# A change to a kernel

A Trainium2 kernel in raw Bass. Each change is traced through the code before it is run; then its result is given, and at the end why.

## The inputs

From the reference program:

~~~python
kernel_name = 'mk_decoder_postln_d1_seqx_r8_0b9aef'
~~~

The reference program's inputs, by name, type and shape:

~~~text
x: float32 [16, 256, 128]
ctx_1024: float32 [16, 1601, 128]
L0_attn_Wr: float32 [128, 128]
L0_attn_Wk: float32 [128, 128]
L0_attn_Wv: float32 [128, 128]
L0_attn_Wo: float32 [128, 128]
L0_attn_decay: float32 [128]
L0_attn_ln_w: float32 [128]
L0_xattn_Wq: float32 [128, 1024]
L0_xattn_bq: float32 [1024]
L0_xattn_Wk: float32 [128, 1024]
L0_xattn_bk: float32 [1024]
L0_xattn_Wv: float32 [128, 1024]
L0_xattn_bv: float32 [1024]
L0_xattn_Wo: float32 [1024, 128]
L0_xattn_bo: float32 [128]
L0_ffn_Wr: float32 [128, 8]
L0_ffn_W1: float32 [8, 128, 512]
L0_ffn_W2: float32 [8, 512, 128]
~~~

## The kernel

This version passes the check below. Parts that the changes do not touch are left out, as marked.

~~~python
from contextlib import ExitStack
import concourse.bass as bass
from concourse import mybir
P = 128
F32 = mybir.dt.float32
F32R = mybir.dt.float32r
I32 = mybir.dt.int32
ALU = mybir.AluOpType
ACT = mybir.ActivationFunctionType
AX = mybir.AxisListType
HELD = 1
HELD_EXP = 4
class Chain:
    def __init__(self, eng, sem):
        self.eng, self.sem, self.base, self.steps = eng, sem, 0, 0
    def __call__(self, instruction):
        instruction.then_inc(self.sem, 1)
        self.steps += 1
        self.eng.wait_ge(self.sem, self.base + self.steps)
    def enter(self, turn, per_turn):
        self.start = self.base + self.steps
        self.base, self.steps, self.per_turn = self.start + turn * per_turn, 0, per_turn
    def leave(self, turns):
        assert self.steps == self.per_turn, (self.steps, self.per_turn)
        self.base, self.steps = self.start + turns * self.per_turn, 0
def decoder_layer(nc, x, ctx, Wr, Wk, Wv, Wo, decay, ln_w, xWq, xbq, xWk, xbk, xWv, xbv, xWo, xbo,
                  fWr, fW1, fW2, out):
    B, T, D = x.shape
    KEYS = ctx.shape[1]
    AD = xWq.shape[1]
    DH = 64
    H = AD // DH
    NJ = H // 2
    QT = T // P
    KT = -(-KEYS // P)
    KREM = KEYS - (KT - 1) * P
    NT = B * QT
    E = fWr.shape[1]
    F = fW1.shape[2]
    FC = F // P
    CAP = max(-(-B * T // E), 1)
    ST = CAP // P
    SLOTS = E * CAP
    AB = B // 2
    ATILES = 2 * QT
    AN = 2 * T
    SCALE = DH ** -0.5
    NG = NT // 4
    assert D == P and QT == 2 and H == 16 and CAP % P == 0 and B % 2 == 0 and ATILES == 4
    CH = (KEYS - 1) // 4
    assert 4 * CH + 1 == KEYS and CH % 2 == 0
    KEY0 = [0, CH, 2 * CH, 3 * CH]
    WID = [CH, CH, CH + 2, CH + 2]
    KPAD = KEYS + 1
    PART = [0, CH, 2 * CH, 3 * CH + 1, KEYS]
    xe_dram = nc.dram_tensor("slots_in", [SLOTS, D], F32, kind="Internal").ap()
    ye_dram = nc.dram_tensor("slots_out", [SLOTS + 1, D], F32, kind="Internal").ap()
    with ExitStack() as stack:
        def sb(name, shape, dt=F32):
            return stack.enter_context(nc.sbuf_tensor(name, shape, dt))
        def sem(name):
            return stack.enter_context(nc.semaphore(name))
        ps = stack.enter_context(nc.psum_tensor("ps", [P, 8, 512], F32))
# ... lines 64 to 100 left out
        x1T_all = sb("x1T_all", [P, B * T])
        r_all = sb("r_all", [P, B * NJ + 1, 2 * QT])
        prob_T = sb("prob_T", [P, 2, KT, T])
        region = prob_T[:, :, :, :].rearrange("p h k t -> p (h k t)")
        xT, th, ksb, y, ysq, t2 = (region[:, n * AN:(n + 1) * AN] for n in range(6))
        t1 = region[:, NT * P:NT * P + AN] if NT * P > 6 * AN else region[:, 6 * AN:7 * AN]
# ... lines 107 to 118 left out
        pad = sb("pad", [P, 4])
        ctx_raw = sb("ctx_raw", [P, KT, P])
        ctx_f = sb("ctx_f", [P, KEYS])
        ctx_hi = sb("ctx_hi", [P, KPAD], F32R)
# ... lines 123 to 128 left out
        q_lo = sb("q_lo", [P, 2, T], F32R)
        r_cur = sb("r_cur", [P, 1, 2 * QT])
        prob = sb("prob", [P, 2, KT * P])
        v_pair = sb("v_pair", [P, KT, P])
        mx = sb("mx", [P, 2, 4])
        nmx = sb("nmx", [P, 2])
# ... lines 135 to 137 left out
        rden = sb("rden", [P, 4])
        rspread = sb("rspread", [P, QT, P])
        rdT = sb("rdT", [P, QT, P])
        x2_rows = sb("x2_rows", [P, QT, P])
        heads_T = sb("heads_T", [P, NJ, T])
        logit = sb("logit", [P, NT, E])
# ... lines 144 to 226 left out
        rden_ok = sem("rden_ok")
        pv_ok = sem("pv_ok")
        rdT_ok = sem("rdT_ok")
        norm_ok = sem("norm_ok")
        y_ps = sem("y_ps")
        y_read = sem("y_read")
# ... lines 233 to 260 left out
        RING = (4, 5, 7)
        NRB = len(RING)
        K_CHUNKS = [list(range(4 * c, min(4 * c + 4, KT))) for c in range(-(-KT // 4))]
        NC = len(K_CHUNKS)
        assert NC == 4
        CHUNKS = ([("v", 0, c) for c in range(NC)] + [("t", 0, c) for c in range(NC - 1)] + [("q", 0, 0)] +
                  [("t", 0, NC - 1)] + [("t", u, c) for u in (1, 2, 3) for c in range(NC)])
        NRING = len(CHUNKS)
        assert NRING % NRB == 0
        AT = {key: i for i, key in enumerate(CHUNKS)}
        BY_ACT = {("v", 0): 1, ("t", 0): 1, ("t", 1): 2, ("t", 2): 2, ("t", 3): 2}
        OWNER = ["query" if kind == "q" else "act" if c < BY_ACT[kind, u] else "dve" for kind, u, c in CHUNKS]
        RING_ACT = OWNER.count("act")
        RING_DVE = OWNER.count("dve")
        RING_FULL = RING_ACT + RING_DVE
        def filled(i):
            return i + 1 - OWNER[:i + 1].count("query")
        QBANK = RING[AT[("q", 0, 0)] % NRB]
        def emptied(i):
            return OWNER[:i + 1].count("act"), OWNER[:i + 1].count("dve")
        C_IN = ctx.rearrange("b k d -> (b k) d")
        block = stack.enter_context(nc.Block())
        @block.sync
        def _(sp):
            for held in (f_out, g_out,):
                sp.sem_inc(held, HELD)
            def load(dst, src, loaded=weights_in):
                sp.dma_start(dst, src).then_inc(loaded, 16)
# ... lines 289 to 306 left out
            def load_tokens(i, dst, loaded):
                sp.dma_start(dst[:, :, :], x[bass.ds(i * 2, 2)].rearrange(
                    "b (t p) d -> p (b t) d", p=P)).then_inc(loaded, 16)
# ... lines 310 to 317 left out
            def load_context(b):
                sp.dma_start(ctx_raw[:, 0:KT - 1, :], C_IN[bass.ds(b * KEYS, (KT - 1) * P)].rearrange(
                    "(t p) d -> p t d", p=P)).then_inc(ctx_in, 16)
                sp.dma_start(ctx_raw[0:KREM, KT - 1, :],
                             C_IN[bass.ds(b * KEYS + (KT - 1) * P, KREM)]).then_inc(ctx_in, 16)
            load_context(0)
            with sp.Fori(1, B) as b:
                sp.wait_ge(ctx_tr, b * NC + HELD)
                load_context(b)
            sp.wait_ge(ctx_tr, B * NC + HELD)
            load_context(0)
            def load_weights(i, s):
                sp.dma_start(w1_sb[:, s, :], fW1[bass.ds(i * 2 + s, 1)].rearrange(
                    "o d f -> (o d) f")).then_inc(f_in[s], 16)
                sp.dma_start(w2_sb[:, s, :, :], fW2[bass.ds(i * 2 + s, 1)].rearrange(
                    "o (c p) d -> p (o c) d", p=P)).then_inc(f_in[s], 16)
            def load_slots(i, s):
                sp.dma_start(xe[:, s, :, :], xe_dram[bass.ds(i * (2 * CAP) + s * CAP, CAP)].rearrange(
                    "(t p) d -> p t d", p=P)).then_inc(f_in[s], 16)
            def store_outputs(i, s):
                sp.wait_ge(f_y_sb, i * 2 + s + 1 + HELD)
                sp.dma_start(ye_dram[bass.ds(i * (2 * CAP) + s * CAP, CAP)].rearrange(
                    "(t p) d -> p t d", p=P), ye[:, s, :, :]).then_inc(f_out, 16)
# ... lines 341 to 360 left out
        def _(pool):
# ... lines 362 to 375 left out
            nc.gpsimd.memset(wk_T[:, :, :, :], 0.0).then_inc(zero_parts, 1)
            own(nc.gpsimd.memset(v_pair[:, KT - 1, :], 0.0))
            own(nc.gpsimd.memset(prob[:, 0, :], 0.0))
            nc.gpsimd.memset(prob[:, 1, :], 0.0).then_inc(masks_ready, 1)
            pool.wait_ge(masks_ready, 4)
            def power(dst, src, ready, count, done):
                pool.wait_ge(ready, count)
                nc.gpsimd.tensor_tensor(dst, src, minus_half[:, 0:src.shape[-1]], ALU.pow).then_inc(done, 1)
# ... lines 384 to 388 left out
            def stage_tokens(b):
                pool.wait_ge(q_ps, b * NJ + HELD)
                nc.gpsimd.tensor_copy(x1T_cur[:, :], x1T_all[:, bass.ds(b * T, T)]).then_inc(x1T_staged, 1)
            def stage_pair(pair, j):
                pool.wait_ge(consts_ready, 1)
                pool.wait_ge(q_ps, pair + HELD)
                pool.wait_ge(q_f_ok, pair + HELD)
                nc.gpsimd.tensor_copy(m_cur[:, :, :], m_tab[:, bass.ds(j * 2, 2), :]).then_inc(m_staged, 1)
                nc.gpsimd.tensor_copy(qb_cur[:, :], qb_tab[:, bass.ds(j * 2, 2)]).then_inc(m_staged, 1)
            def finish_norm(b, n_batches):
                power(rstd[:, 0:QT], ve[:, 0:QT], b_var, n_batches, b_pow)
                pool.wait_ge(consts_ready, 1)
                pool.wait_ge(b_pow, n_batches)
                for qt in range(QT):
                    last = nc.gpsimd.tensor_scalar(x2_rows[:, qt, :], hrow[:, qt, :], mv[:, qt, 0:1],
                                                   rstd[:, qt:qt + 1], ALU.subtract, ALU.mult)
                last.then_inc(x2_rows_ok, 1)
                pool.wait_ge(x2_rows_ok, n_batches)
                nc.gpsimd.tensor_copy(x_all[:, bass.ds(b * QT, QT), :], x2_rows[:, :, :]).then_inc(x2_ok, 1)
            pool.wait_ge(a_x1T_kept, AB + HELD)
            stage_tokens(0)
# ... lines 410 to 437 left out
        def _(act):
            for held in (q_f_ok, a_x1T_kept, ring_act, f_relu,):
                act.sem_inc(held, HELD)
            act.sem_inc(exp_ok, HELD_EXP)
            copy = nc.scalar.copy
            act.wait_ge(tern_in, 16 * 6)
            nc.scalar.activation(dec[:, 0:1], decay_c[:, :], ACT.Exp, scale=-1.0).then_inc(decay_exp, 1)
            act.wait_ge(setup_tr, 1)
            copy(wq_T[:, :, :], ps[:, 1:3, :].rearrange("p a (b n) -> p (a b) n", n=P)).then_inc(setup_ev_act, 1)
            act.wait_ge(setup_tr, 3)
            copy(w_T[:, 0:3, :], ps[:, 0, 0:3 * P].rearrange("p (m n) -> p m n", m=3)).then_inc(setup_ev_act, 1)
            act.wait_ge(setup_mm, 1)
            nc.scalar.mul(m_tab[:, :, :], ps[:, 0:4, :].rearrange("p a (b n) -> p (a b) n", n=P), SCALE)\
                .then_inc(tables_act, 1)
            def tokens(i):
                act.wait_ge(a_xT_ps, i + 1 + HELD)
                copy(xT[:, :], ps[:, 0, :]).then_inc(a_xT, 1)
            def keys(i):
                act.wait_ge(a_rkv, i * 3 + 2)
                copy(ksb[:, :], ps[:, 2, :]).then_inc(a_gate, 1)
            def gate(i):
                act.wait_ge(a_rkv, i * 3 + 1)
                nc.scalar.activation(th[:, :], ps[:, 1, :], ACT.Tanh, scale=0.5).then_inc(a_gate, 1)
            def squares(i):
                act.wait_ge(a_y, i + 1)
                act.wait_ge(a_o, i * 2 + HELD)
                nc.scalar.activation(ysq[:, :], y[:, :], ACT.Square).then_inc(a_ysq, 1)
            def keep_x1T(i):
                act.wait_ge(a_x1T_ps, i + 1 + HELD)
                copy(x1Ts[:, :], ps[:, 6, :]).then_inc(a_x1T, 1)
                copy(x1T_all[:, bass.ds(i * AN, AN)], ps[:, 6, :]).then_inc(a_x1T_kept, 1)
            def step(i, first):
                tokens(i)
                act.wait_ge(a_kv, i)
                keys(i)
                squares(i - 1)
                gate(i)
                if not first:
                    keep_x1T(i - 2)
# ... lines 477 to 484 left out
            keep_x1T(AB - 1)
            def query_out(n_pairs):
                act.wait_ge(q_ps, n_pairs + HELD)
                nc.scalar.activation(q_f[:, 0, :], ps[:, QBANK, 0:T], ACT.Identity, bias=qb_cur[:, 0:1])
                nc.scalar.activation(q_f[:, 1, :], ps[:, QBANK, T:2 * T], ACT.Identity, bias=qb_cur[:, 1:2])\
                    .then_inc(q_f_ok, 1)
            def query_high(n_pairs):
                act.wait_ge(q_f_ok, n_pairs + HELD)
                copy(q_hi[:, :, :], q_f[:, :, :]).then_inc(q_hi_ok, 1)
            act.wait_ge(m_staged, 2)
            query_out(1)
            query_high(1)
            def context_high(n_batches):
                for c, tiles in enumerate(K_CHUNKS):
                    n = sum(P if k < KT - 1 else KREM for k in tiles)
                    k0 = tiles[0] * P
                    act.wait_ge(ctx_tr, n_batches * NC + c + 1 + HELD)
                    copy(ctx_hi[:, k0:k0 + n], ps[:, RING[c % NRB], 0:n]).then_inc(ctx_hi_ok, 1)
                    copy(ctx_f[:, k0:k0 + n], ps[:, RING[c % NRB], 0:n]).then_inc(ctx_f_ok, 1)
            context_high(0)
            with act.Fori(0, B) as b:
                with act.Fori(0, NJ) as j:
                    pair = b * NJ + j
                    def ring(key):
                        i = AT[key]
                        if OWNER[i] != "act":
                            return
                        kind, u, c = key
                        act.wait_ge(ring_full, pair * RING_FULL + filled(i))
                        src = ps[:, RING[i % NRB], :].rearrange("p (k n) -> p k n", n=P)
                        tiles = K_CHUNKS[c]
                        if kind == "v":
                            copy(v_pair[:, tiles[0]:tiles[-1] + 1, :], src[:, 0:len(tiles), :])\
                                .then_inc(ring_act, 1)
                        else:
                            copy(prob_T[:, u % 2, tiles[0]:tiles[-1] + 1, u // 2 * P:u // 2 * P + P],
                                 src[:, 0:len(tiles), :]).then_inc(ring_act, 1)
                    def exps(u):
                        act.wait_ge(row_max, pair * 4 + u + 1)
                        bias = nbias[:, u % 2:u % 2 + 1]
                        for c in range(4):
                            nc.scalar.activation(prob[:, u % 2, PART[c]:PART[c + 1]],
                                                 ps[:, c, PART[c] - KEY0[c]:PART[c + 1] - KEY0[c]], ACT.Exp,
                                                 bias=bias, accum_out=esum[:, u, c:c + 1]).then_inc(exp_ok, 1)
                    def spread(qt):
                        act.wait_ge(pv_ok, pair * 2 + qt + 1)
                        copy(rdT[:, qt, :], ps[:, 6, 2 * qt * P + P:2 * qt * P + 2 * P]).then_inc(rdT_ok, 1)
                    ring(("v", 0, 0))
                    exps(0)
                    for c in range(NC):
                        ring(("t", 0, c))
                    exps(1)
                    act.wait_ge(q_lo_ok, pair + 1 + HELD)
                    act.wait_ge(m_staged, pair * 2 + 4)
                    query_out(pair + 2)
                    for c in range(NC):
                        ring(("t", 1, c))
                    exps(2)
                    for c in range(NC):
                        ring(("t", 2, c))
                    exps(3)
                    spread(0)
                    for c in range(NC):
                        ring(("t", 3, c))
                    act.wait_ge(scores, pair * 16 + 16)
                    query_high(pair + 2)
                    spread(1)
                context_high(b + 1)
            with act.Fori(0, NG // 2) as i:
                for s in range(2):
                    act.wait_ge(c_tr, i * 2 + s + 1 + HELD)
                    copy(x2T[s], ps[:, s, :]).then_inc(c_xT, 1)
            act.wait_ge(c_lm, 1)
            nc.scalar.activation(ex[:, :, :], lm[:, :, :], ACT.Exp).then_inc(c_exp, 1)
            with act.Fori(0, E // 2) as i:
                for s in range(2):
                    act.wait_ge(f_tr, i * 2 + s + 1)
                    copy(xeT[:, s, :], ps[:, 0 + s, 0:CAP]).then_inc(f_xT, 1)
                    for f in range(FC):
                        act.wait_ge(f_h, i * (2 * FC) + s * FC + f + 1)
                        nc.scalar.activation(hT[:, s, f, :], ps[:, 2 + f, 0:CAP], ACT.Relu).then_inc(f_relu, 1)
        @block.vector
        def _(dve):
            for held in (a_h, q_lo_ok, ring_dve, norm_ok, y_read, c_logit_kept, f_y_sb, a_r,):
                dve.sem_inc(held, HELD)
            own = Chain(dve, dve_own)
            v = nc.vector
            dve.wait_ge(tern_in, 16 * 6)
            own(v.tensor_reduce(w_sum[:, :], w_rows[:, :, :], AX.X, ALU.add, apply_absolute_value=True))
            own(v.tensor_scalar(w_scale[:, :], w_sum[:, :], 1.0 / D, 1e-5, ALU.mult, ALU.max))
            own(v.tensor_scalar(w_half[:, :], w_scale[:, :], 0.5, None, ALU.mult))
            own(v.tensor_scalar(w_nhalf[:, :], w_scale[:, :], -0.5, None, ALU.mult))
            for m in range(4):
                own(v.tensor_scalar(w_tmp[:, m, :], w_rows[:, m, :], w_half[:, m:m + 1], None, ALU.is_gt))
                own(v.scalar_tensor_tensor(w_tern[:, m, :], w_rows[:, m, :], w_nhalf[:, m:m + 1],
                                           w_tmp[:, m, :], ALU.is_lt, ALU.subtract))
                own(v.scalar_tensor_tensor(w_tmp[:, m, :], w_tern[:, m, :], w_scale[:, m:m + 1],
                                           w_rows[:, m, :], ALU.mult, ALU.add))
                v.tensor_tensor(w_tern[:, m, :], w_rows[:, m, :], w_tmp[:, m, :], ALU.subtract)\
                    .then_inc(tern_ready, 1)
            dve.wait_ge(zero_parts, 1)
            dve.wait_ge(setup_tr, 2)
            v.tensor_copy(wk_T[0:64, 0, :, :], ps[0:64, 3:5, :].rearrange("p a (b n) -> p (a b) n", n=P))\
                .then_inc(setup_ev_dve, 1)
            v.tensor_copy(wk_T[64:P, 1, :, :], ps[64:P, 3:5, :].rearrange("p a (b n) -> p (a b) n", n=P))\
                .then_inc(setup_ev_dve, 1)
            dve.wait_ge(setup_tr, 3)
            dve.wait_ge(setup_ev_act, 2)
            v.tensor_scalar(w_T[:, 3, :], ps[:, 0, 3 * P:4 * P], lnw_c[:, :], None, ALU.mult)\
                .then_inc(setup_ev_dve, 1)
            own(v.memset(bk_m[:, :, :], 0.0))
# ... lines 596 to 620 left out
            def carry_wait(n=0):
                v.memset(pad[:, n:n + 1], 0.0)
            def moments(tiles):
                for t in range(tiles):
                    last = v.bn_stats(stats[:, t, :], hrow[:, t, :])
                own(last)
                carry_wait()
                for t in range(tiles):
                    last = v.bn_aggr(mv[:, t, :], stats[:, t, :])
                own(last)
            flat = lambda a: a[:, :, :].rearrange("p b t -> p (b t)")
            def key_value(i):
                dve.wait_ge(a_gate, i * 2 + 1)
                dve.wait_ge(a_rkv, i * 3 + 3)
                v.tensor_tensor(t1[:, :], ksb[:, :], ps[:, 3, :], ALU.mult).then_inc(a_kv, 1)
                dve.wait_ge(a_kv, i + 1)
                v.tensor_tensor(t2[:, :], t1[:, :], flat(inv_scale), ALU.mult).then_inc(a_kv2, 1)
            def state(i):
                dve.wait_ge(a_kv2, i + 1)
                own(v.tensor_tensor_scan(t1[:, :], flat(carry), t2[:, :], 0.0, ALU.mult, ALU.add))
                v.tensor_tensor(t2[:, :], t1[:, :], flat(half_scale), ALU.mult).then_inc(a_state, 1)
            def gated(i):
                dve.wait_ge(a_gate, i * 2 + 2)
                dve.wait_ge(a_state, i + 1)
                v.scalar_tensor_tensor(y[:, :], th[:, :], 1.0, t2[:, :], ALU.add, ALU.mult).then_inc(a_y, 1)
            def mean_square(i):
                dve.wait_ge(a_o, i * 2 + 2 + HELD)
                v.tensor_scalar(ms[:, :], ps[:, 5, 0:4], 1.0 / D, 1e-6, ALU.mult, ALU.add).then_inc(a_var, 1)
            def residual(i):
                dve.wait_ge(a_xres, i * 16 + 16)
                dve.wait_ge(a_pow, i * 2 + 1)
                for t in range(4):
                    last = v.scalar_tensor_tensor(hrow[:, t, :], ps[:, 4, t * P:t * P + P], rms[:, t:t + 1],
                                                  xres[:, t, :], ALU.mult, ALU.add)
                last.then_inc(a_h, 1)
                dve.wait_ge(a_h, i + 1 + HELD)
                moments(4)
                v.tensor_scalar(ve[:, :], mv[:, :, 1], 1e-5, None, ALU.add).then_inc(a_var, 1)
            def normed(i):
                dve.wait_ge(a_pow, i * 2 + 2)
                dve.wait_ge(a_x1_kept, i + HELD)
                dve.wait_ge(a_x1T_ps, i + HELD)
                for t in range(4):
                    last = v.tensor_scalar(x1s[:, t, :], hrow[:, t, :], mv[:, t, 0:1], rstd[:, t:t + 1],
                                           ALU.subtract, ALU.mult)
                last.then_inc(a_x1, 1)
            def row_parts(i):
                dve.wait_ge(a_r_ps, i + 1)
                for bb in range(2):
                    for qt in range(QT):
                        t = bb * QT + qt
                        last = v.tensor_tensor(r_all[:, bass.ds(i * 2 * NJ + bb * NJ, NJ), 2 * qt:2 * qt + 2],
                                               ps[:, 7, t * H:t * H + H].rearrange("p (j h) -> p j h", h=2),
                                               kb_const[:, :].rearrange("p (j h) -> p j h", h=2), ALU.add)
                last.then_inc(a_r, 1)
# ... lines 676 to 678 left out
            def step(i, first):
                key_value(i)
                mean_square(i - 1)
                state(i)
                residual(i - 1)
                gated(i)
                if not first:
                    row_parts(i - 2)
                normed(i - 1)
# ... lines 688 to 698 left out
            def query_low(n_pairs):
                dve.wait_ge(q_hi_ok, n_pairs)
                v.tensor_tensor(q_lo[:, :, :], q_f[:, :, :], q_hi[:, :, :].bitcast(F32), ALU.subtract)\
                    .then_inc(q_lo_ok, 1)
            query_low(1)
            PAIR_STEPS = 1 + 4 * 2 + 2 * 2
            def context_low(n_batches):
                for c, tiles in enumerate(K_CHUNKS):
                    n = sum(P if k < KT - 1 else KREM for k in tiles)
                    k0 = tiles[0] * P
                    dve.wait_ge(ctx_f_ok, n_batches * NC + c + 1)
                    v.tensor_tensor(ctx_lo[:, k0:k0 + n], ctx_f[:, k0:k0 + n],
                                    ctx_hi[:, k0:k0 + n].bitcast(F32), ALU.subtract).then_inc(ctx_lo_ok, 1)
            def stage_r(pair):
                own(v.tensor_copy(r_cur[:, :, :], r_all[:, bass.ds(pair, 1), :]))
            context_low(0)
            own(v.memset(r_all[:, B * NJ:B * NJ + 1, :], 0.0))
            own(v.tensor_copy(r_cur[:, :, :], r_all[:, 0:1, :]))
            with dve.Fori(0, B) as b:
                start = own.base + own.steps
                EPI = 1 + 2
                with dve.Fori(0, NJ) as j:
                    pair = b * NJ + j
                    own.base, own.steps = start + b * (NJ * PAIR_STEPS + EPI) + j * PAIR_STEPS, 0
                    def ring(key):
                        i = AT[key]
                        if OWNER[i] != "dve":
                            return
                        kind, u, c = key
                        dve.wait_ge(ring_full, pair * RING_FULL + filled(i))
                        src = ps[:, RING[i % NRB], :].rearrange("p (k n) -> p k n", n=P)
                        tiles = K_CHUNKS[c]
                        if kind == "v":
                            rows = KREM if tiles[-1] == KT - 1 else P
                            v.tensor_copy(v_pair[0:rows, tiles[0]:tiles[-1] + 1, :],
                                          src[0:rows, 0:len(tiles), :]).then_inc(ring_dve, 1)
                        else:
                            v.tensor_copy(prob_T[:, u % 2, tiles[0]:tiles[-1] + 1, u // 2 * P:u // 2 * P + P],
                                          src[:, 0:len(tiles), :]).then_inc(ring_dve, 1)
                    def maxima(u):
                        s = u % 2
                        for c in range(4):
                            dve.wait_ge(scores, pair * 16 + 4 * u + c + 1)
                            last = v.tensor_reduce(mx[:, s, c:c + 1], ps[:, c, 0:WID[c]], AX.X, ALU.max)
                        own(last)
                        own(v.tensor_reduce(nmx[:, s:s + 1], mx[:, s, :], AX.X, ALU.max, negate=True))
                        r = r_cur[:, 0, u:u + 1]
                        v.scalar_tensor_tensor(nbias[:, s:s + 1], nmx[:, s:s + 1], r, r, ALU.subtract,
                                               ALU.add).then_inc(row_max, 1)
                    def row_sums(qt):
                        dve.wait_ge(exp_ok, pair * 16 + 8 * qt + 8 + HELD_EXP)
                        own(v.tensor_reduce(den[:, 2 * qt:2 * qt + 2], esum[:, 2 * qt:2 * qt + 2, :], AX.X, ALU.add))
                        own(v.reciprocal(rden[:, 2 * qt:2 * qt + 2], den[:, 2 * qt:2 * qt + 2]))
                        v.tensor_copy(rspread[:, qt, :].rearrange("p (h d) -> p h d", h=2),
                                      rden[:, 2 * qt:2 * qt + 2, None].broadcast_to([P, 2, DH])).then_inc(rden_ok, 1)
                    def normalise(qt):
                        dve.wait_ge(rdT_ok, pair * 2 + qt + 1)
                        v.tensor_tensor(heads_T[:, bass.ds(j, 1), qt * P:qt * P + P],
                                        ps[:, 6, 2 * qt * P:2 * qt * P + P].rearrange("p (a n) -> p a n", a=1),
                                        rdT[:, qt:qt + 1, :], ALU.mult).then_inc(norm_ok, 1)
                    maxima(0)
                    for c in range(NC):
                        ring(("v", 0, c))
                    maxima(1)
                    for c in range(NC):
                        ring(("t", 0, c))
                    maxima(2)
                    for c in range(NC):
                        ring(("t", 1, c))
                    row_sums(0)
                    maxima(3)
                    for c in range(NC):
                        ring(("t", 2, c))
                    row_sums(1)
                    normalise(0)
                    for c in range(NC):
                        ring(("t", 3, c))
                    query_low(pair + 2)
                    dve.wait_ge(row_max, pair * 4 + 4)
                    stage_r(pair + 1)
                    normalise(1)
                assert own.steps == PAIR_STEPS, own.steps
                own.base, own.steps = start + b * (NJ * PAIR_STEPS + EPI) + NJ * PAIR_STEPS, 0
                context_low(b + 1)
                dve.wait_ge(a_x1_kept, AB + HELD)
                dve.wait_ge(x2_ok, b + HELD)
                own(v.tensor_tensor(hrow[:, 0:QT, :], x_all[:, bass.ds(b * QT, QT), :],
                                    bo_all[:, None, :].broadcast_to([P, QT, P]), ALU.add))
                dve.wait_ge(y_ps, b + 1)
                v.tensor_tensor(hrow[:, 0:QT, :], ps[:, 6, 0:QT * P].rearrange("p (t n) -> p t n", n=P),
                                hrow[:, 0:QT, :], ALU.add)\
                    .then_inc(y_read, 1)
                dve.wait_ge(y_read, b + 1 + HELD)
                moments(QT)
                v.tensor_scalar(ve[:, 0:QT], mv[:, 0:QT, 1], 1e-5, None, ALU.add).then_inc(b_var, 1)
                assert own.steps == EPI, own.steps
            own.base, own.steps = start + B * (NJ * PAIR_STEPS + EPI), 0
            dve.wait_ge(x2_ok, B + HELD)
            with dve.Fori(0, NG // 2) as i:
                dve.wait_ge(c_tr, i * 2 + HELD)
                carry_wait()
                for s in range(2):
                    v.tensor_copy(x2s[s], x_all[:, bass.ds(i * 8 + 4 * s, 4), :]).then_inc(c_staged, 1)
                for s in range(2):
                    dve.wait_ge(c_logit, i * 2 + s + 1)
                    carry_wait(1 + s)
                    v.tensor_copy(logit[:, bass.ds(i * 8 + 4 * s, 4), :],
                                  ps[:, 2 + s, 0:4 * E].rearrange("p (t e) -> p t e", e=E)).then_inc(c_logit_kept, 1)
            dve.wait_ge(c_logit_kept, NG + HELD)
            over = lambda a: a[:, :, None].broadcast_to([P, NT, E])
            own(v.tensor_reduce(tmax[:, :], logit[:, :, :], AX.X, ALU.max))
            v.tensor_tensor(lm[:, :, :], logit[:, :, :], over(tmax), ALU.subtract).then_inc(c_lm, 1)
            dve.wait_ge(c_lm, 1)
            own(v.tensor_scalar(rk[:, :, :], lm[:, :, :], 0.0, None, ALU.is_ge))
            own(v.scalar_tensor_tensor(one_hot[:, :, :].rearrange("p t e -> p (t e)"),
                                       rk[:, :, :].rearrange("p t e -> p (t e)"), -float(E),
                                       iota8[:, :, :].rearrange("p t e -> p (t e)"), ALU.mult, ALU.add))
            own(v.tensor_reduce(vmin[:, :], one_hot[:, :, :], AX.X, ALU.min))
            v.tensor_tensor(rk[:, :, :], one_hot[:, :, :], over(vmin), ALU.is_equal).then_inc(c_hot, 1)
            dve.wait_ge(c_exp, 1)
            own(v.tensor_reduce(tden[:, :], ex[:, :, :], AX.X, ALU.add))
            own(v.reciprocal(ptok[:, :], tden[:, :]))
            own(v.memset(cmask[:, :, :], 1.0))
            own(v.memset(cmask[:, :, 0:1], 0.0))
            dve.wait_ge(c_rank_ps, 2)
# ... lines 824 to 867 left out
        def _(pe):
            for held in (ctx_tr, q_ps, c_tr, a_x1T_ps, a_xT_ps, a_o, f_y,):
                pe.sem_inc(held, HELD)
            mm = nc.tensor.matmul
            tr = nc.tensor.transpose
            pe.wait_ge(masks_ready, 6)
# ... lines 874 to 886 left out
            for h in range(H):
                last = mm(ps[:, h // 4, h % 4 * P:h % 4 * P + P], wq_T[:, h // 2, :], wk_T[:, h % 2, h // 2, :],
                          start=True, stop=True)
            last.then_inc(setup_mm, 1)
            pe.wait_ge(weights_in, 16 * 7)
            pe.wait_ge(setup_ev_dve, 4)
            for h in range(H):
                mm(ps[:, 5, h:h + 1], wk_T[:, h % 2, h // 2, :], bq_c[:, h // 2:h // 2 + 1], start=True, stop=True)
            for j in range(NJ):
                mm(ps[:, 5, H + 2 * j:H + 2 * j + 2], wq_T[:, j, :], bk_m[:, j, :], start=True, stop=True)
            for j in range(NJ):
                mm(ps[:, 5, 2 * H + 2 * j:2 * H + 2 * j + 2], bq_c[:, j:j + 1].broadcast_to([P, P]), bk_m[:, j, :],
                   start=True, stop=True)
            for j in range(NJ):
                last = mm(ps[:, 6, 0:P], bv_c[:, j:j + 1].broadcast_to([P, P]), wo_rows[:, j, :],
                          start=(j == 0), stop=(j == NJ - 1))
            last.then_inc(setup_mm, 1)
            pe.wait_ge(tables_act, 1)
            pe.wait_ge(tables_dve, 4)
            def token_transposes(i):
                pe.wait_ge(a_x, i * 16 + 16)
                for t in range(4):
                    last = tr(ps[:, 0, t * P:t * P + P], xs[:, t, :], ident[:, :])
                last.then_inc(a_xT_ps, 1)
            def rkv(i):
                pe.wait_ge(a_xT, i + 1)
                for m in range(3):
                    mm(ps[:, 1 + m, :], w_T[:, m, :], xT[:, :], start=True, stop=True).then_inc(a_rkv, 1)
            def out_product(i):
                pe.wait_ge(a_y, i + 1)
                for t in range(4):
                    last = mm(ps[:, 4, t * P:t * P + P], y[:, t * P:t * P + P], w_T[:, 3, :], start=True, stop=True)
                last.then_inc(a_o, 1)
                pe.wait_ge(a_ysq, i + 1)
                for t in range(4):
                    last = mm(ps[:, 5, t:t + 1], ysq[:, t * P:t * P + P], ones[:, 0:1], start=True, stop=True)
                last.then_inc(a_o, 1)
            def x1_products(i):
                pe.wait_ge(a_x1, i + 1)
                pe.wait_ge(a_x1T_kept, i + HELD)
                for t in range(4):
                    last = tr(ps[:, 6, t * P:t * P + P], x1s[:, t, :], ident[:, :])
                last.then_inc(a_x1T_ps, 1)
                pe.wait_ge(a_x1T, i + 1)
                pe.wait_ge(a_r, i + HELD)
                for t in range(4):
                    last = mm(ps[:, 7, t * H:t * H + H], x1Ts[:, t * P:t * P + P], kb_tab[:, :], start=True, stop=True)
                last.then_inc(a_r_ps, 1)
            def step(i, first):
                token_transposes(i)
                pe.wait_ge(a_gate, i * 2)
                pe.wait_ge(a_kv, i)
                rkv(i)
                out_product(i - 1)
                if not first:
                    x1_products(i - 2)
            token_transposes(0)
            rkv(0)
            step(1, True)
            with pe.Fori(2, AB) as i:
                step(i, False)
            out_product(AB - 1)
            x1_products(AB - 2)
            x1_products(AB - 1)
            pe.wait_ge(a_r, AB + HELD)
            pe.wait_ge(a_x1T_kept, AB + HELD)
            def queries():
                for h in range(2):
                    last = mm(ps[:, QBANK, h * T:h * T + T], m_cur[:, h, :], x1T_cur[:, :], start=True, stop=True)
                last.then_inc(q_ps, 1)
            pe.wait_ge(x1T_staged, 1)
            pe.wait_ge(m_staged, 2)
            queries()
            def context(n_batches, chunks):
                for c in chunks:
                    if c == 0:
                        pe.wait_ge(ctx_in, n_batches * 32 + 32)
                    if c >= NRB:
                        pe.wait_ge(ctx_f_ok, n_batches * NC + c - NRB + 1)
                    for n, k in enumerate(K_CHUNKS[c]):
                        rows = P if k < KT - 1 else KREM
                        last = tr(ps[:, RING[c % NRB], n * P:n * P + rows], ctx_raw[0:rows, k, :],
                                  ident[0:rows, 0:rows])
                    last.then_inc(ctx_tr, 1)
            pe.wait_ge(q_f_ok, 1 + HELD)
            context(0, range(NC))
            EARLY = 1
            with pe.Fori(0, B) as b:
                with pe.Fori(0, NJ) as j:
                    pair = b * NJ + j
                    def unit_scores(u):
                        h, q0 = u % 2, u // 2 * P
                        for c in range(4):
                            pe.wait_ge(exp_ok, pair * 16 + 4 * (u - 1) + c + 1 + HELD_EXP)
                            o = ps[:, c, 0:WID[c]]
                            k0, k1 = KEY0[c], KEY0[c] + WID[c]
                            mm(o, q_hi[:, h, q0:q0 + P], ctx_hi[:, k0:k1], start=True, stop=False)
                            mm(o, q_hi[:, h, q0:q0 + P], ctx_lo[:, k0:k1], start=False, stop=False)
                            mm(o, q_lo[:, h, q0:q0 + P], ctx_hi[:, k0:k1], start=False, stop=True)\
                                .then_inc(scores, 1)
                    def ring(key):
                        i = AT[key]
                        kind, u, c = key
                        if i >= NRB:
                            na, nd = emptied(i - NRB)
                            if OWNER[i - NRB] == "act":
                                pe.wait_ge(ring_act, pair * RING_ACT + na + HELD)
                            elif OWNER[i - NRB] == "dve":
                                pe.wait_ge(ring_dve, pair * RING_DVE + nd + HELD)
                            else:
                                pe.wait_ge(q_f_ok, pair + 2 + HELD)
                        if kind == "q":
                            pe.wait_ge(m_staged, pair * 2 + 4)
                            queries()
                            return
                        bank = RING[i % NRB]
                        for n, k in enumerate(K_CHUNKS[c]):
                            if kind == "v":
                                rows = P if k < KT - 1 else KREM
                                last = mm(ps[0:rows, bank, n * P:n * P + P], ctx_f[:, k * P:k * P + rows],
                                          wv_rows[:, bass.ds(j * P, P)], start=True, stop=True)
                            else:
                                last = tr(ps[:, bank, n * P:n * P + P], prob[:, u % 2, k * P:k * P + P], ident[:, :])
                        last.then_inc(ring_full, 1)
                    def transposed(u):
                        for c in range(NC):
                            parts = next(n for n in range(1, 5) if PART[n] >= min(KEYS, (K_CHUNKS[c][-1] + 1) * P))
                            pe.wait_ge(exp_ok, pair * 16 + 4 * u + parts + HELD_EXP)
                            if (u, c) == (0, NC - 1):
                                ring(("q", 0, 0))
                            ring(("t", u, c))
                    def values(qt, chunks, last_filled):
                        col = 2 * qt * P
                        for c in chunks:
                            i = AT["t", 2 * qt + 1, c]
                            if i > last_filled - NRB:
                                na, nd = emptied(i)
                                if OWNER[i] == "act":
                                    pe.wait_ge(ring_act, pair * RING_ACT + na + HELD)
                                else:
                                    pe.wait_ge(ring_dve, pair * RING_DVE + nd + HELD)
                            for k, h in ((k, h) for k in K_CHUNKS[c] for h in range(2)):
                                mm(ps[h * DH:h * DH + DH, 6, col:col + P], v_pair[:, k, h * DH:h * DH + DH],
                                   prob_T[:, h, k, qt * P:qt * P + P], start=(k == 0), stop=(k == KT - 1))
                        if c == NC - 1:
                            pe.wait_ge(rden_ok, pair * 2 + qt + 1)
                            tr(ps[:, 6, col + P:col + 2 * P], rspread[:, qt, :], ident[:, :]).then_inc(pv_ok, 1)
                    pe.wait_ge(ctx_f_ok, b * NC + NC)
                    pe.wait_ge(ctx_lo_ok, b * NC + NC)
                    pe.wait_ge(q_lo_ok, pair + 1 + HELD)
                    unit_scores(0)
                    for c in range(NC):
                        ring(("v", 0, c))
                    unit_scores(1)
                    transposed(0)
                    pe.wait_ge(norm_ok, pair * 2 + HELD)
                    pe.wait_ge(y_read, b + HELD)
                    unit_scores(2)
                    transposed(1)
                    values(0, range(0, EARLY), AT["t", 1, NC - 1])
                    unit_scores(3)
                    transposed(2)
                    values(0, range(EARLY, NC), AT["t", 2, NC - 1])
                    transposed(3)
                    pe.wait_ge(norm_ok, pair * 2 + 1 + HELD)
                    values(1, range(NC), AT["t", 3, NC - 1])
                context(b + 1, range(NC - 1))
                pe.wait_ge(norm_ok, b * (2 * NJ) + 2 * NJ + HELD)
                for qt in range(QT):
                    for jj in range(NJ):
                        last = mm(ps[:, 6, qt * P:qt * P + P], heads_T[:, jj, qt * P:qt * P + P],
                                  wo_rows[:, jj, :], start=(jj == 0), stop=(jj == NJ - 1))
                    if qt == 0:
                        context(b + 1, [NC - 1])
                last.then_inc(y_ps, 1)
            pe.wait_ge(y_read, B + HELD)
            pe.wait_ge(q_lo_ok, B * NJ + 1 + HELD)
            with pe.Fori(0, NG // 2) as i:
                for s in range(2):
                    pe.wait_ge(c_staged, i * 2 + s + 1)
                    for t in range(4):
                        last = tr(ps[:, s, t * P:t * P + P], x2s[s][:, t, :], ident[:, :])
                    last.then_inc(c_tr, 1)
                for s in range(2):
                    pe.wait_ge(c_xT, i * 2 + s + 1)
                    pe.wait_ge(c_logit_kept, i * 2 + HELD)
                    for t in range(4):
                        last = mm(ps[:, 2 + s, t * E:t * E + E], x2T[s][:, t * P:t * P + P], fwr_sb[:, :],
                                  start=True, stop=True)
                    last.then_inc(c_logit, 1)
            pe.wait_ge(c_hot, 1)
            hot = rk[:, :, :].rearrange("p t e -> p (t e)")
            mm(ps[:, 0, 0:NT * E], tri[:, :], hot, start=True, stop=True).then_inc(c_rank_ps, 1)
            mm(ps[:, 1, 0:NT * E], ones[:, :], hot, start=True, stop=True).then_inc(c_rank_ps, 1)
            pe.wait_ge(c_dest, 1)
            with pe.Fori(0, E // 2) as i:
                for s in range(2):
                    pe.wait_ge(f_in[s], i * 48 + 48)
                    for t in range(ST):
                        last = tr(ps[:, s, t * P:t * P + P], xe[:, s, t, :], ident[:, :])
                    last.then_inc(f_tr, 1)
                    pe.wait_ge(f_xT, i * 2 + s + 1)
                    pe.wait_ge(f_relu, i * (2 * FC) + s * FC + HELD)
                    for f in range(FC):
                        mm(ps[:, 2 + f, 0:CAP], w1_sb[:, s, f * P:f * P + P], xeT[:, s, :], start=True, stop=True)\
                            .then_inc(f_h, 1)
                    pe.wait_ge(f_relu, i * (2 * FC) + s * FC + FC + HELD)
                    pe.wait_ge(f_y_sb, i * 2 + HELD)
                    for t in range(ST):
                        for f in range(FC):
                            last = mm(ps[:, 6 + s, t * P:t * P + P], hT[:, s, f, t * P:t * P + P],
                                      w2_sb[:, s, f, :], start=(f == 0), stop=(f == FC - 1))
                    last.then_inc(f_y, 1)
_INS = ['x', 'ctx_1024', 'L0_attn_Wr', 'L0_attn_Wk', 'L0_attn_Wv', 'L0_attn_Wo', 'L0_attn_decay', 'L0_attn_ln_w',
        'L0_xattn_Wq', 'L0_xattn_bq', 'L0_xattn_Wk', 'L0_xattn_bk', 'L0_xattn_Wv', 'L0_xattn_bv', 'L0_xattn_Wo',
        'L0_xattn_bo', 'L0_ffn_Wr', 'L0_ffn_W1', 'L0_ffn_W2']
def kernel(**inputs):
# ... lines 1104 to 1109 left out
    for name in _INS:
        a = _np.ascontiguousarray(inputs[name])
        arrays[f"in_{name}_dram"] = a
        args.append(nc.dram_tensor(f"in_{name}_dram", a.shape, _mybir.dt.from_np(a.dtype), kind="ExternalInput").ap())
    shape = inputs["x"].shape
    args.append(nc.dram_tensor("out_0_dram", shape, _mybir.dt.float32, kind="ExternalOutput").ap())
# ... lines 1116 to 1119 left out
~~~

## The check

Each version is built for the chip and then run in the instruction-level simulator with its race detector on. The run must end, and the outputs must be finite and agree with the reference within bounds. A version can fail by a data race, a semaphore race, a deadlock, NaN or inf, wrong values, a read of memory that it has not written, or a refusal by the build. The simulator fills memory that was never written with NaN and refuses most reads of bytes that still belong to an earlier tile. The race detector takes semaphore waits and drains, with what follows from them, as order. Queue order serves between TensorE's matmuls and transposes, except in the row-tile case below; on another engine it does not order a compute instruction's write after an earlier compute instruction's read, whatever the distance. It also counts as data races, when nothing orders them, two engines on one PSUM bank and 32-partition quadrant, reads included; two matmuls from different row tiles of one tiling mode into one bank and quadrant; and two Pool instructions in which different Q7 cores both read or both write the same 16 partitions, the cores being counted from each operand's start partition. A wait on an engine's compute instruction covers its earlier compute instructions. Most reads of SBUF or PSUM bytes last written under another tensor's name are refused, padding included.

## Change 1, to the kernel above

~~~diff
--- before.py
+++ after.py
@@ -543,11 +543,11 @@
                     for c in range(NC):
                         ring(("t", 2, c))
                     exps(3)
-                    spread(0)
                     for c in range(NC):
                         ring(("t", 3, c))
                     act.wait_ge(scores, pair * 16 + 16)
                     query_high(pair + 2)
+                    spread(0)
                     spread(1)
                 context_high(b + 1)
             with act.Fori(0, NG // 2) as i:
@@ -770,12 +770,12 @@
                     for c in range(NC):
                         ring(("t", 2, c))
                     row_sums(1)
-                    normalise(0)
                     for c in range(NC):
                         ring(("t", 3, c))
                     query_low(pair + 2)
                     dve.wait_ge(row_max, pair * 4 + 4)
                     stage_r(pair + 1)
+                    normalise(0)
                     normalise(1)
                 assert own.steps == PAIR_STEPS, own.steps
                 own.base, own.steps = start + b * (NJ * PAIR_STEPS + EPI) + NJ * PAIR_STEPS, 0
@@ -970,7 +970,6 @@
                     last.then_inc(ctx_tr, 1)
             pe.wait_ge(q_f_ok, 1 + HELD)
             context(0, range(NC))
-            EARLY = 1
             with pe.Fori(0, B) as b:
                 with pe.Fori(0, NJ) as j:
                     pair = b * NJ + j
@@ -1015,21 +1014,25 @@
                             if (u, c) == (0, NC - 1):
                                 ring(("q", 0, 0))
                             ring(("t", u, c))
-                    def values(qt, chunks, last_filled):
-                        col = 2 * qt * P
+                    def values(chunks):
+                        both = ps[:, 6, :].rearrange("p (q n) -> p q n", n=2 * P)
                         for c in chunks:
-                            i = AT["t", 2 * qt + 1, c]
-                            if i > last_filled - NRB:
+                            for u in (2, 3):
+                                i = AT["t", u, c]
                                 na, nd = emptied(i)
+                                if u == 2 and OWNER[i] == OWNER[AT["t", 3, c]]:
+                                    continue
                                 if OWNER[i] == "act":
                                     pe.wait_ge(ring_act, pair * RING_ACT + na + HELD)
                                 else:
                                     pe.wait_ge(ring_dve, pair * RING_DVE + nd + HELD)
                             for k, h in ((k, h) for k in K_CHUNKS[c] for h in range(2)):
-                                mm(ps[h * DH:h * DH + DH, 6, col:col + P], v_pair[:, k, h * DH:h * DH + DH],
-                                   prob_T[:, h, k, qt * P:qt * P + P], start=(k == 0), stop=(k == KT - 1))
-                        if c == NC - 1:
+                                mm(both[h * DH:h * DH + DH, :, 0:P], v_pair[:, k, h * DH:h * DH + DH],
+                                   prob_T[:, h, k, :].rearrange("p (q n) -> p q n", n=P),
+                                   start=(k == 0), stop=(k == KT - 1))
+                        for qt in range(QT):
                             pe.wait_ge(rden_ok, pair * 2 + qt + 1)
+                            col = 2 * qt * P
                             tr(ps[:, 6, col + P:col + 2 * P], rspread[:, qt, :], ident[:, :]).then_inc(pv_ok, 1)
                     pe.wait_ge(ctx_f_ok, b * NC + NC)
                     pe.wait_ge(ctx_lo_ok, b * NC + NC)
@@ -1039,17 +1042,14 @@
                         ring(("v", 0, c))
                     unit_scores(1)
                     transposed(0)
+                    unit_scores(2)
+                    transposed(1)
+                    unit_scores(3)
+                    transposed(2)
+                    transposed(3)
                     pe.wait_ge(norm_ok, pair * 2 + HELD)
                     pe.wait_ge(y_read, b + HELD)
-                    unit_scores(2)
-                    transposed(1)
-                    values(0, range(0, EARLY), AT["t", 1, NC - 1])
-                    unit_scores(3)
-                    transposed(2)
-                    values(0, range(EARLY, NC), AT["t", 2, NC - 1])
-                    transposed(3)
-                    pe.wait_ge(norm_ok, pair * 2 + 1 + HELD)
-                    values(1, range(NC), AT["t", 3, NC - 1])
+                    values(range(NC))
                 context(b + 1, range(NC - 1))
                 pe.wait_ge(norm_ok, b * (2 * NJ) + 2 * NJ + HELD)
                 for qt in range(QT):
~~~

### Trace

1. The diff, hunk by hunk.
- ACT: `spread(0)` moves from before the four `ring(("t", 3, c))` to after `query_high(pair + 2)`, next to `spread(1)`. Touches `pv_ok`, PSUM bank 6, `rdT`, `rdT_ok`.
- DVE: `normalise(0)` moves to after `stage_r(pair + 1)`, next to `normalise(1)`. Touches `rdT_ok`, bank 6, `heads_T`, `norm_ok`.
- PE: `EARLY` goes.
- PE: `values(chunks)` covers both query tiles with one matmul per (k, h), output `both[h * DH:h * DH + DH, :, 0:P]`. Ring waits are per chunk for u = 2, 3, and the two `rspread` transposes follow in a `qt` loop.
- PE: all scores and transposes come first, then the waits `norm_ok >= pair * 2 + HELD` and `y_read`, then `values(range(NC))`. The wait `norm_ok >= pair * 2 + 1 + HELD` is gone.

2. Operand shapes. `ps[:, 6, :]` is [128, 512]. With n = 256, `both` is [128, 2, 256], so `both[0:64, :, 0:P]` is [64, 2, 128] at columns 0..127 and 256..383. `prob_T[:, h, k, :]` is [128, 256], viewed as [128, 2, 128]. The moving count is 256, within 512, and the output stays inside the 2 KiB of bank 6. The stationary operand `v_pair[:, k, h*64 : h*64+64]` is [128, 64] as before. Is any operand illegal? Output partitions start at 0 or 64, in fp32, in one bank; the printed shapes agree.

3. Accumulation bits. h = 0 writes quadrants 0 and 1, h = 1 quadrants 2 and 3, interleaved over k. Does `start=(k == 0)` of h = 1 clear h = 0's partial sums? The Trainium skill's PSUM page says that a first matmul clears bits for its bank only over the quadrants it writes, so no. Both query tiles of one h share one instruction, so there is no second opening inside a group. The two transposes into columns 128..255 and 384..511 come after the final k and clear bits only, not data. The sums stay intact.

4. Are the ring waits enough? Indices: v = 0..3; t0 = 4, 5, 6; q = 7; t0 c3 = 8; t1 = 9..12; t2 = 13..16; t3 = 17..20. Owners: ACT has v0, t0c0 and c0, c1 of t1, t2, t3 (8); DVE has the other 12. For each c, t2 and t3 have one owner, so u = 2 is skipped and t3's wait stands: c = 0 gives ACT 7, c = 1 ACT 8, c = 2 DVE 11, c = 3 DVE 12, each plus `pair` times its total and HELD.
At c = 1, `v_pair` tiles 4..7 come from DVE (i = 1) while only ACT is waited on here. Who orders that? The PE already waited for entry i − 3 in each `ring` call: i = 1 at ring 4, and everything up to i = 17 by ring 20. So v, t0, t1 and t2 are all covered, and t3 by the new waits. No byte is read early.

5. Reuse in the next pair. `prob_T` and `v_pair` are rewritten by ACT and DVE only after `ring_full` from PE work issued after `values`. PE matmuls complete in program order, so those reads are over. `rspread[:, 0]` is rewritten by the next `row_sums(0)`, and DVE has by then passed `normalise(1)`, which follows `rdT_ok`, which follows `pv_ok` from both transposes. `rdT` is rewritten after the next `pv_ok`, and PE issues that only after `norm_ok >= pair * 2 + HELD`. These hold.

6. Deadlock? PE needs `rden_ok` of `pair * 2 + 1` and `+ 2`. DVE issues both `row_sums` before its t3 rings, needing only `exp_ok` up to 16 in the pair. ACT gives that in `exps(3)`, which needs `row_max` 4 from `maxima(3)`, which needs `unit_scores(3)`. `query_high` needs scores 16, already issued; `query_low` needs only `query_high`. Then `spread(0)` needs `pv_ok` 1, `normalise(0)` needs `rdT_ok` 1, and so on. The PE's wait on `norm_ok` concerns the previous pair: at pair 0 it asks for 1 (HELD), at pair 1 for 3. Nothing circular appears. `PAIR_STEPS` is unaffected, as `normalise` makes no `own` call.

7. Bank 6 between the two query tiles, at pair 0. The PE end of `values` does, for qt = 0 and then 1:
`pe.wait_ge(rden_ok, pair * 2 + qt + 1)` and `tr(ps[:, 6, col + P:col + 2 * P], rspread[:, qt, :], ident[:, :]).then_inc(pv_ok, 1)`.
So transpose 0 writes columns 128..255 and sets `pv_ok` to 1; transpose 1 writes columns 384..511 and sets it to 2.
ACT's `spread(0)` does `act.wait_ge(pv_ok, pair * 2 + qt + 1)`, that is `pv_ok >= 1`, then copies `ps[:, 6, 128:256]`.
Question: what orders this ACT read against PE's transpose 1? The wait at 1 is met by transpose 0 alone. Before its second transpose the PE waits only for `rden_ok >= 2`, an increment from `row_sums(1)` on DVE, which does not depend on `spread(0)`. Before the change, `pe.wait_ge(norm_ok, pair * 2 + 1 + HELD)` held back every bank 6 write of tile 1 until `normalise(0)` had run, hence until `spread(0)` had. That wait is removed and nothing replaces it.
The columns are disjoint, yet both cover all four quadrants of bank 6. The Trainium skill's PSUM page says that hardware does not arbitrate and that disjoint columns of one bank and quadrant still collide. The check counts it too. This is an unordered PE write beside an ACT read.

8. The same gap with DVE. `normalise(0)` waits `rdT_ok >= 1` and reads `ps[:, 6, 0:128]`. ACT, having finished `spread(0)`, waits `pv_ok >= 2` for `spread(1)` and reads `ps[:, 6, 384:512]`. Nothing on ACT waits for `norm_ok`. So ACT and DVE read bank 6 in all quadrants with no order between them, and reads against reads count. `rdT_ok` 1 precedes `normalise(0)`, while `spread(1)` is the next ACT instruction after the increment, so the two naturally overlap. Does ACT's late position help? Being behind `query_high` may in practice delay `spread(0)` past transpose 1, but no semaphore makes it so. Even then the overlap of `spread(1)` with `normalise(0)` remains.

9. Remaining places. The out projection into bank 6 waits `norm_ok` for all sixteen of the batch, and `y_read` guards the next batch's `values`. Scores moved ahead of the `norm_ok` and `y_read` waits touch banks 0..3, and the rings banks 4, 5, 7, so neither uses bank 6. Those moves close.

10. Weighing. Operands, accumulation, ring counts and progress hold. What fails is mutual exclusion on PSUM bank 6: ACT `spread(0)` against the PE's second transpose, and ACT `spread(1)` against DVE `normalise(0)`, already in pair 0. Both are unordered on every schedule in terms of semaphores. The values themselves would probably be right, and no hang is expected before the detector meets this. The forecast is a data race of the PSUM bank kind.

Verdict before the run: it fails with a data race (chance of passing: 4 in 100).

### Result

The version failed with a data race.

~~~text
PsumBankConflict: PSUM bank conflict (core 0): Activation READ(ps) and the earlier PE WRITE(ps) both use PSUM bank 6, partitions 0-31, and nothing orders them: the earlier instruction is PE instruction #418 and engine Activation is only synchronized with PE instructions through #417.
Prior Instruction I-2423 :  PE Matmult wait:S[rden_ok]>=R[PE_tmp_2420] out=[dt.float32@ps_set+3456:[[4096, 128], [1, 128]]] in=[dt.float32@ident_set:[[128, 128], [1, 128]], dt.float32@rspread_set+128:[[256, 128], [1, 128]]] start_tensor_calc=True stop_tensor_calc=True is_transpose=True tile_size=(128, 128) tile_position=(0, 0)  update:S[pv_ok]++1
Current Instruction I-840 : ACT TensorCopy wait:S[pv_ok]>=R[Activation_tmp_837] out=[dt.float32@rdT_set:[[256, 128], [1, 128]]] in=[dt.float32@ps_set+3200:[[4096, 128], [1, 128]]]  update:S[rdT_ok]++1
~~~

## Trying a fix

Step 7 found this: the Activation read, I-840, is `spread(0)` on bank 6, and PE's I-2423 into `ps_set+3456` is the second transpose. A repair must make both spreads wait for both transposes and, for step 8's pair, both normalises wait for both spreads.

~~~diff
--- before.py
+++ after.py
@@ -528,5 +528,5 @@
                                                  bias=bias, accum_out=esum[:, u, c:c + 1]).then_inc(exp_ok, 1)
                     def spread(qt):
-                        act.wait_ge(pv_ok, pair * 2 + qt + 1)
+                        act.wait_ge(pv_ok, pair * 2 + 2)
                         copy(rdT[:, qt, :], ps[:, 6, 2 * qt * P + P:2 * qt * P + 2 * P]).then_inc(rdT_ok, 1)
                     ring(("v", 0, 0))
@@ -753,5 +753,5 @@
                                       rden[:, 2 * qt:2 * qt + 2, None].broadcast_to([P, 2, DH])).then_inc(rden_ok, 1)
                     def normalise(qt):
-                        dve.wait_ge(rdT_ok, pair * 2 + qt + 1)
+                        dve.wait_ge(rdT_ok, pair * 2 + 2)
                         v.tensor_tensor(heads_T[:, bass.ds(j, 1), qt * P:qt * P + P],
                                         ps[:, 6, 2 * qt * P:2 * qt * P + P].rearrange("p (a n) -> p a n", a=1),
~~~

Bank 6 then passes from PE to ACT at `pv_ok` 2, to DVE at `rdT_ok` 2, and back to PE at `norm_ok` 3 for the next pair. Both increments precede any wait that needs them, and neither transpose needs a spread of its own pair, so no cycle appears. The next pair's increments follow the `norm_ok` wait. The remaining risk is a fault that the early stop hid, such as wrong values from the merged matmul; a pass is likely. Chance of passing: 90 in 100.

The patched version passed the check.

The pass confirms that the patched waits leave no unordered use of bank 6 that the detector reports, and that the moved blocks neither hang nor give wrong values; the patched version was not run on a chip. The patch cures the fault and keeps all of the change's merging. It is not the only repair, although the paragraph before the patch says that a repair must order the uses in this way. By the code, a wait for `norm_ok` at `pair * 2 + 1 + HELD` before the second transpose would also order all uses of bank 6; that was not run. It gives up overlaps between `spread(0)` and the second transpose, and between `normalise(0)` and `spread(1)`, which bank 6 does not allow. Neither hunk was tested alone.

## Why change 1 failed

The deciding rule is in the Trainium skill's PSUM page and in the check: two engines may not use one bank and quadrant unordered, even in disjoint columns, and reads count against reads.

Before the change, `pe.wait_ge(norm_ok, pair * 2 + 1 + HELD)` before `values(1, ...)` put every bank 6 write of tile 1, and so `spread(1)` too, after `spread(0)` and `normalise(0)`. Change 1 removes that wait, while `spread(0)` and `normalise(0)` still wait only for counts that the first transpose leads to.

On a chip, an overlap raises `PSUM_COLLISION` and mostly returns wrong data to the reader, by the PSUM page. Whether this pair overlaps in time was not run.

The trace in hindsight. Step 7 decided it, by finding the removed wait. Recounted: ACT owns 8 ring entries and DVE 12, the last four waits are 7, 8, 11 and 12, and `norm_ok` asks for 1 and then 3.

Step 8's fault, `spread(1)` against `normalise(0)`, is not in the message and was not run alone. Steps 8 and 10 leave out a third unordered pair: before the patch `normalise(0)` waited for `rdT_ok` at 1, which follows only the `qt` = 0 transpose, so its read of bank 6 was unordered with the `qt` = 1 transpose too. In the patched version the wait for `rdT_ok` at `pair * 2 + 2` puts both normalises after both spreads, and so after both transposes, which removes both pairs.

The patched version keeps the merged matmul, the per-chunk ring waits and the moved `norm_ok` and `y_read` waits, so its pass agrees with steps 2 to 6 and 9 in the simulator, apart from the thresholds of `pv_ok` and `rdT_ok` for tile 0 in step 6, which are now 2 at pair 0. It also bears out step 10's expectation about the values there, since nothing in the arithmetic was patched.

To carry over. When work on two tiles sharing a PSUM bank is merged and a wait between the tiles is dropped, check that each read of the bank on another engine is ordered with every write to it in the same quadrants: either the reader's count covers the write, or the write waits for the reader. Check also that reads on different engines are ordered with each other. Both hold even where the columns are disjoint.
